# Separate normalised-row buffer for routing, with a later copy into the scatter rows and moved scatter waits

A Trainium2 kernel in raw Bass, reviewed for correctness before it was run.

## The reference

~~~python
import numpy as np
import jax
import jax.numpy as jnp
def _softmax(x, axis=-1):
    return jax.nn.softmax(x, axis=axis)
def _gelu(x):
    return jax.nn.gelu(x, approximate=True)
def _silu(x):
    return jax.nn.silu(x)
def _sigmoid(x):
    return jax.nn.sigmoid(x)
def _layernorm(x, axis=-1, eps=1e-05):
    m = jnp.mean(x, axis=axis, keepdims=True)
    v = jnp.var(x, axis=axis, keepdims=True)
    return (x - m) / jnp.sqrt(v + eps)
def _scatter_add(tgt, idx, src, axis=0):
    return tgt.at[idx].add(src)
def _segment_sum(src, seg, n):
    return jax.ops.segment_sum(src, seg, n)
kernel_name = 'mk_early_fusion_d1_tok_img768_r4_a693d9'
def setup_inputs(seed: int=0):
    np.random.seed(seed)
    _w = jnp.asarray
    def _rec_inputs():
        import jax
        import jax.numpy as jnp
        _rk = jax.random.key(seed)
        x = -0.000147625 + 0.999875 * jax.random.normal(jax.random.fold_in(_rk, 1), (64, 12, 224, 224), jnp.float32)
        txt = -0.0221329 + 10 * jax.random.normal(jax.random.fold_in(_rk, 2), (64, 32, 192), jnp.float32)
        return (x, txt)
    x, txt = _rec_inputs()
    def _L0_tok_setup():
        import jax, jax.numpy as jnp
        import numpy as np
        IMG = 224
        PATCH = 16
        EMBED = 192
        C = 12
        B = 64
        key = jax.random.key(seed)
        k1, k2 = jax.random.split(key)
        x = jax.random.normal(k1, (B, C, IMG, IMG), dtype=jnp.float32)
        channel_weights = jax.random.normal(k2, (C, EMBED), dtype=jnp.float32)
        return {'x': x, 'channel_weights': channel_weights}
    _L0_tok_all = _L0_tok_setup()
    _L0_tok_in = {k: v for k, v in _L0_tok_all.items() if k in ('channel_weights',)}
    del _L0_tok_all
    def _L0_attn_setup():
        import jax, jax.numpy as jnp
        import numpy as np
        N_HEAD = 12
        N_EMBD = 192
        BLOCK = 512
        THETA = 10000.0
        def _rope_tables(head_dim, end, theta=THETA):
            half = head_dim // 2
            freqs = 1.0 / theta ** (jnp.arange(0, head_dim, 2, dtype=jnp.float32) / head_dim)
            t = jnp.arange(end, dtype=jnp.float32)
            ang = jnp.outer(t, freqs)
            return (jnp.cos(ang), jnp.sin(ang))
        def _apply_rope(x, cos, sin):
            B, H, T, hd = x.shape
            xr = x.reshape(B, H, T, hd // 2, 2)
            x0, x1 = (xr[..., 0], xr[..., 1])
            c = cos[None, None, :T, :]
            s = sin[None, None, :T, :]
            o0 = x0 * c - x1 * s
            o1 = x0 * s + x1 * c
            return jnp.stack([o0, o1], axis=-1).reshape(B, H, T, hd)
        key = jax.random.key(seed)
        ks = jax.random.split(key, 9)
        B, T, C = (2, 512, N_EMBD)
        std = 0.02
        return {'x': jax.random.normal(ks[0], (B, T, C), jnp.float32), 'norm_scale': jnp.ones((C,), jnp.float32), 'norm_bias': jnp.zeros((C,), jnp.float32), 'W_attn': jax.random.normal(ks[1], (C, 3 * C), jnp.float32) * std, 'b_attn': jax.random.normal(ks[2], (3 * C,), jnp.float32) * std, 'W_proj': jax.random.normal(ks[3], (C, C), jnp.float32) * std, 'b_proj': jax.random.normal(ks[4], (C,), jnp.float32) * std, 'sinks': jax.random.normal(ks[5], (N_HEAD,), jnp.float32) * 0.5, 'rezero': jax.random.normal(ks[6], (1,), jnp.float32) * 0.1}
    _L0_attn_all = _L0_attn_setup()
    _L0_attn_in = {k: v for k, v in _L0_attn_all.items() if k in ('norm_scale', 'norm_bias', 'W_attn', 'b_attn', 'W_proj', 'b_proj', 'sinks', 'rezero')}
    del _L0_attn_all
    def _L0_ffn_setup():
        import jax, jax.numpy as jnp
        import numpy as np
        import math
        B, S, D = (4, 1024, 192)
        E = 8
        TOP_K = 2
        H = 512
        CAP_F = 1.25
        EPS = 1e-06
        ALPHA = 1.0
        key = jax.random.key(seed)
        k0, k1, k2, k3 = jax.random.split(key, 4)
        x = jax.random.normal(k0, (B, S, D), jnp.float32)
        gate_w = jax.random.normal(k1, (E, D), jnp.float32) * 0.02
        w13 = jax.random.normal(k2, (E, 2 * H, D), jnp.float32) * 0.02
        w2 = jax.random.normal(k3, (E, D, H), jnp.float32) * 0.02
        norm_w = jnp.ones((E, D), jnp.float32)
        return {'x': x, 'gate_w': gate_w, 'w13': w13, 'w2': w2, 'norm_w': norm_w}
    _L0_ffn_all = _L0_ffn_setup()
    _L0_ffn_in = {k: v for k, v in _L0_ffn_all.items() if k in ('gate_w', 'w13', 'w2', 'norm_w')}
    del _L0_ffn_all
    return {'x': x, 'txt': txt, 'L0_tok_channel_weights': _L0_tok_in['channel_weights'], 'L0_attn_norm_scale': _L0_attn_in['norm_scale'], 'L0_attn_norm_bias': _L0_attn_in['norm_bias'], 'L0_attn_W_attn': _L0_attn_in['W_attn'], 'L0_attn_b_attn': _L0_attn_in['b_attn'], 'L0_attn_W_proj': _L0_attn_in['W_proj'], 'L0_attn_b_proj': _L0_attn_in['b_proj'], 'L0_attn_sinks': _L0_attn_in['sinks'], 'L0_attn_rezero': _L0_attn_in['rezero'], 'L0_ffn_gate_w': _L0_ffn_in['gate_w'], 'L0_ffn_w13': _L0_ffn_in['w13'], 'L0_ffn_w2': _L0_ffn_in['w2'], 'L0_ffn_norm_w': _L0_ffn_in['norm_w']}
def reference(x, txt, L0_tok_channel_weights, L0_attn_norm_scale, L0_attn_norm_bias, L0_attn_W_attn, L0_attn_b_attn, L0_attn_W_proj, L0_attn_b_proj, L0_attn_sinks, L0_attn_rezero, L0_ffn_gate_w, L0_ffn_w13, L0_ffn_w2, L0_ffn_norm_w):
    import jax
    import jax.numpy as jnp
    def _L0_tok_ref(x, channel_weights):
        import jax, jax.numpy as jnp
        import numpy as np
        IMG = 224
        PATCH = 16
        EMBED = 192
        C = 12
        B = 64
        Bb, Cc, H, W = x.shape
        K = PATCH
        n = H // K
        pooled = x.reshape(Bb, Cc, n, K, n, K).sum(axis=(3, 5))
        out = jnp.einsum('bcij,ce->bije', pooled, channel_weights)
        return out.reshape(Bb, n * n, EMBED)
    def _L0_attn_ref(x, norm_scale, norm_bias, W_attn, b_attn, W_proj, b_proj, sinks, rezero):
        import jax, jax.numpy as jnp
        import numpy as np
        N_HEAD = 12
        N_EMBD = 192
        BLOCK = 512
        THETA = 10000.0
        def _rope_tables(head_dim, end, theta=THETA):
            half = head_dim // 2
            freqs = 1.0 / theta ** (jnp.arange(0, head_dim, 2, dtype=jnp.float32) / head_dim)
            t = jnp.arange(end, dtype=jnp.float32)
            ang = jnp.outer(t, freqs)
            return (jnp.cos(ang), jnp.sin(ang))
        def _apply_rope(x, cos, sin):
            B, H, T, hd = x.shape
            xr = x.reshape(B, H, T, hd // 2, 2)
            x0, x1 = (xr[..., 0], xr[..., 1])
            c = cos[None, None, :T, :]
            s = sin[None, None, :T, :]
            o0 = x0 * c - x1 * s
            o1 = x0 * s + x1 * c
            return jnp.stack([o0, o1], axis=-1).reshape(B, H, T, hd)
        B, T, C = x.shape
        H = N_HEAD
        hd = C // H
        xn = norm_scale * x + norm_bias
        qkv = xn @ W_attn + b_attn
        q, k, v = jnp.split(qkv, 3, axis=-1)
        q = q.reshape(B, T, H, hd).transpose(0, 2, 1, 3)
        k = k.reshape(B, T, H, hd).transpose(0, 2, 1, 3)
        v = v.reshape(B, T, H, hd).transpose(0, 2, 1, 3)
        cos, sin = _rope_tables(hd, T)
        q = _apply_rope(q, cos, sin)
        k = _apply_rope(k, cos, sin)
        scale = 1.0 / jnp.sqrt(jnp.float32(hd))
        att = jnp.einsum('bhqd,bhkd->bhqk', q, k) * scale
        causal = jnp.tril(jnp.ones((T, T), dtype=bool))
        att = jnp.where(causal[None, None], att, -jnp.inf)
        sink_col = jnp.broadcast_to(sinks.reshape(1, H, 1, 1), (B, H, T, 1))
        att = jnp.concatenate([sink_col, att], axis=-1)
        att = jax.nn.softmax(att, axis=-1)[..., 1:]
        y = jnp.einsum('bhqk,bhkd->bhqd', att, v)
        y = y.transpose(0, 2, 1, 3).reshape(B, T, C)
        y = (y @ W_proj + b_proj) * rezero
        return y
    def _L0_ffn_ref(x, gate_w, w13, w2, norm_w):
        import jax, jax.numpy as jnp
        import numpy as np
        import math
        B, S, D = (4, 1024, 192)
        E = 8
        TOP_K = 2
        H = 512
        CAP_F = 1.25
        EPS = 1e-06
        ALPHA = 1.0
        Bx, Sx, Dx = x.shape
        N = Bx * Sx
        cap = int(math.ceil(CAP_F * TOP_K * N / E))
        xf = x.reshape(N, Dx)
        logits = xf.astype(jnp.float32) @ gate_w.T
        probs = jax.nn.softmax(logits, axis=-1)
        top_p, top_i = jax.lax.top_k(probs, TOP_K)
        w = top_p / jnp.sum(top_p, axis=-1, keepdims=True)
        flat_e = top_i.reshape(-1)
        onehot = jax.nn.one_hot(flat_e, E, dtype=jnp.int32)
        pos = jnp.take_along_axis(jnp.cumsum(onehot, axis=0) - 1, flat_e[:, None], axis=1)[:, 0]
        keep = pos < cap
        didx = flat_e * cap + jnp.minimum(pos, cap - 1)
        safe = jnp.where(keep, didx, E * cap)
        x_rep = jnp.repeat(xf, TOP_K, axis=0)
        buf = jnp.zeros((E * cap + 1, Dx), x.dtype).at[safe].set(x_rep)
        buf = buf[:-1].reshape(E, cap, Dx)
        z = 2.0 * buf
        z = z * jax.lax.rsqrt(jnp.mean(z * z, axis=-1, keepdims=True) + EPS)
        z = z * norm_w[:, None, :]
        gu = jnp.einsum('ecd,ehd->ech', z, w13)
        g, u = jnp.split(gu, 2, axis=-1)
        y = buf + ALPHA * jnp.einsum('ech,edh->ecd', jax.nn.silu(g) * u, w2)
        y_tok = y.reshape(E * cap, Dx)[didx]
        cw = (w.reshape(-1) * keep.astype(w.dtype)).astype(x.dtype)
        out = (cw[:, None] * y_tok).reshape(N, TOP_K, Dx).sum(axis=1)
        return out.reshape(Bx, Sx, Dx)
    h = _L0_tok_ref(x, L0_tok_channel_weights)
    h = jnp.concatenate([h, txt], axis=1)
    h = h + _L0_attn_ref(_layernorm(h, axis=-1), L0_attn_norm_scale, L0_attn_norm_bias, L0_attn_W_attn, L0_attn_b_attn, L0_attn_W_proj, L0_attn_b_proj, L0_attn_sinks, L0_attn_rezero)
    h = h + _L0_ffn_ref(_layernorm(h, axis=-1), L0_ffn_gate_w, L0_ffn_w13, L0_ffn_w2, L0_ffn_norm_w)
    return h
_drawn_inputs = setup_inputs
def setup_inputs(seed=0):
    import zlib
    import numpy as np
    out = dict(_drawn_inputs(seed))
    spreads = {'L0_attn_norm_scale': (1.0, 0.6),
     'L0_attn_norm_bias': (0.0, 0.8),
     'L0_ffn_norm_w': (1.0, 0.6)}
    factors = {'L0_attn_W_attn': 8.0,
     'L0_attn_b_attn': 8.0,
     'L0_attn_W_proj': 8.0,
     'L0_attn_b_proj': 8.0,
     'L0_attn_sinks': 8.0,
     'L0_ffn_gate_w': 8.0,
     'L0_ffn_w13': 8.0,
     'L0_ffn_w2': 8.0}
    for name, (base, spread) in spreads.items():
        noise = np.random.default_rng([zlib.crc32(name.encode()), seed]).standard_normal(out[name].shape)
        drawn = base * np.exp(spread * noise) if base else spread * noise
        out[name] = jnp.asarray(drawn.astype(out[name].dtype))
    for name, factor in factors.items():
        out[name] = (out[name] * factor).astype(out[name].dtype)
    return out
~~~

## The kernel before

This version passed the check below.

Parts that the change does not touch are left out, as marked.

~~~python
import math
from contextlib import ExitStack
import numpy as np
import concourse.bass as bass
from concourse import mybir
IMG, PATCH, CH = 224, 16, 12
SIDE = IMG // PATCH
HALF = PATCH // 2
XP = CH * HALF
XF = 2 * IMG
BANDS = ((0, 5), (5, 10), (10, SIDE))
NG = len(BANDS)
D = 192
HEADS, HD = 12, 16
PAIRS = HEADS // 2
TOP = 2 * PAIRS + 2
TXT = 32
T = SIDE * SIDE + TXT
TT = T // 2
IMG1 = SIDE * SIDE - TT
C = D // 2
C1 = C + 1
E, TOPK, HID = 8, 2, 512
NEG = -1e30
FAR = 1 << 20
RW = 204
COL_W, COL_ID = D, D + E
LN_EPS, RMS_EPS = 1e-5, 1e-6
SUB = 4
ROWS = TT * SUB
# ... lines 31 to 76 left out
CONST_NAMES = ["cos", "sin", "ident", "mask_q0", "low", "sel", "split", "small",
# ... lines 78 to 92 left out
def build(nc, x, txt, chan_w, norm_scale, norm_bias, w_attn, b_attn, w_proj, b_proj, sinks,
# ... lines 94 to 96 left out
    ALU, ACT, AX = mybir.AluOpType, mybir.ActivationFunctionType, mybir.AxisListType
    B = x.shape[0]
    TOKENS = B * T
    CAP = capacity(TOKENS)
    SLOTS = E * CAP
    FILLS = CAP // T
    TILES = CAP // ROWS
    assert FILLS * T == CAP and TILES * ROWS == CAP and TILES % 2 == 0 and B % 2 == 0
    assert CAP % (2 * T) == 0
    moe_rows = nc.dram_tensor("moe_rows", [SLOTS + 2 * ROWS, RW], fp32).ap()
    ctx = ExitStack()
    with ctx:
        def sb(name, shape, dt=fp32):
            return ctx.enter_context(nc.sbuf_tensor(name, shape, dt))
        def sem(name):
            return ctx.enter_context(nc.semaphore(name))
        bank = [ctx.enter_context(nc.psum_tensor(f"bank{i}", [128, 512], fp32)) for i in range(8)]
# ... lines 114 to 151 left out
        xn_t = sb("xn_t", [C1, 2, T])
        rot_c = sb("rot_c", [TT, 2, 2 * D])
        rot_s = sb("rot_s", [TT, 2, 2 * D])
        b_row, b_fold = (r[0:1, :, :].rearrange("p t n -> p (t n)")[:, 0:3 * D] for r in (rot_c, rot_s))
        qk = sb("qk", [TT, 2, 2 * HEADS, 4, HD], fp32r)
        val = [sb(f"val{i}", [TT + 1, 2, HEADS, 32]) for i in range(2)]
        pieces = sb("pieces", [128, 16 * HID + 4 * ROWS], fp32r)
        QF, KF = HEADS * T, PAIRS * 2 * (TT + 1)
        assert 2 * (QF + KF) <= 16 * HID + 4 * ROWS
        q_t = [pieces[:, QF * i:QF * (i + 1)].rearrange("p (a n) -> p a n", a=HEADS) for i in range(2)]
        k_t = [pieces[:, 2 * QF + KF * i:2 * QF + KF * (i + 1)].rearrange("p (a t n) -> p a t n", a=PAIRS, t=2)
               for i in range(2)]
        top = sb("top", [TT, 2, HEADS])
        shift = sb("shift", [TT, 2, 2, TOP])
        shift_hi = sb("shift_hi", [TOP, 2, 2, TT], fp32r)
        shift_t = sb("shift_t", [128, 2, 3, TT], fp32r)
        prob = sb("prob", [128, HEADS * T])
        staging, start = {}, 0
        for name, rows, width in (("mask_q0", TT, 4 * TT), ("low", 128, 3 * TT), ("sel", 128, HEADS * (TT + 1)),
                                  ("before", TT, TT), ("sink_col", 128, HEADS)):
            staging[name] = prob[0:rows, start:start + width]
            start += width
        prob0 = prob[0:TT + 1, :].rearrange("p (a n) -> p a n", a=HEADS)
        prob1 = sb("prob1", [TT, HEADS, TT])
        y_t = sb("y_t", [128, 3, T])
        rden = sb("rden", [TT, 2, HEADS])
        yn = sb("yn", [TT, 2, 2, C1])
        yn_t = sb("yn_t", [C1, 2, T])
        h2 = [sb(f"h2_{i}", [TT, 2, D]) for i in range(2)]
        st2 = sb("st2", [TT, 2, 6])
        mv2 = sb("mv2", [TT, 2, 2])
        rstd2 = sb("rstd2", [TT, 2])
        scaled2 = sb("scaled2", [TT, 2])
        shifted2 = sb("shifted2", [TT, 2])
        var2 = sb("var2", [TT, 2])
        row = [sb(f"row{i}", [TT, 2, RW]) for i in range(2)]
        xf_t = sb("xf_t", [C, 2, T])
        best = sb("best", [TT, 2, 8])
        best_i = sb("best_i", [TT, 2, 8], u32)
        best_f = bank[7][0:TT, 32:36]
        place = bank[7][0:TT, 48:48 + 2 * E].rearrange("p (t e) -> p t e", t=2)
        gexp = sb("gexp", [TT, 2])
        gden = sb("gden", [TT, 2])
        gw = bank[7][0:TT, 36:40]
        hot = sb("hot", [TT, 2, 2, E])
        counts = [sb(f"counts{i}", [TT, 3, E], bf16) for i in range(2)]
        seen, hot_sum = ([c[:, rows, :] for c in counts] for rows in (0, slice(1, 3)))
        over = sb("over", [TT, 2, E])
        pick = sb("pick", [TT, 2, 2, E])
        wpick = sb("wpick", [TT, 2, 2, E])
        slot_f = sb("slot_f", [TT, 4])
        slot = [sb(f"slot{i}", [TT, 4], u32) for i in range(2)]
        token = sb("token", [TT, 2])
        taken = 0
        def view(parts, a, b):
            nonlocal taken
            taken += a * b
            assert taken <= 2 * SIDE * XF
            return arena[0:parts, taken - a * b:taken].rearrange("p (a b) -> p a b", a=a)
        w_raw = view(128, 2, 2 * HID)
        xr = [view(TT, SUB, RW) for _ in range(2)]
        z = view(TT, SUB, 256)
        act_g = view(128, 2, ROWS)
        hid = view(128, 4, ROWS)
        xw = view(TT, SUB, D)
        ys = [view(TT, SUB, D) for _ in range(2)]
        nw = sb("nw", [128, 2])
        w_dn2 = [sb(f"w_dn2_{i}", [128, 4, 2, D], fp32r) for i in range(2)]
        hid2 = sb("hid2", [128, 4, 2, ROWS], fp32r)
        w_hi, w_lo = ([pieces[:, 4 * HID * i:4 * HID * (i + 1)].rearrange("p (a n) -> p a n", a=2) for i in pair]
                      for pair in ((0, 1), (2, 3)))
        w_dn = [prob[:, 4 * D * i:4 * D * (i + 1)].rearrange("p (j n) -> p j n", j=4) for i in range(2)]
        sq = prob[0:TT, 8 * D:(8 + SUB) * D].rearrange("p (s n) -> p s n", s=SUB)
# ... lines 225 to 241 left out
        h2_stored = [sem(f"h2_stored{i}") for i in range(2)]
        scattered = [sem(f"scattered{i}") for i in range(2)]
        spare_set = sem("spare_set")
        x_folded = sem("x_folded")
        x_pooled = sem("x_pooled")
        h_summed = sem("h_summed")
        h_copied = sem("h_copied")
        h_kept = sem("h_kept")
        ln1_step, ln1_done = sem("ln1_step"), sem("ln1_done")
        xn_turned, xn_ready = sem("xn_turned"), sem("xn_ready")
        qk_made = [sem(f"qk_made{t}") for t in range(2)]
        v_made, v_ready = sem("v_made"), sem("v_ready")
        qk_read = [sem(f"qk_read{t}") for t in range(2)]
        qk_rotated = [sem(f"qk_rotated{t}") for t in range(2)]
        qk_high = [sem(f"qk_high{t}") for t in range(2)]
        qk_low = [sem(f"qk_low{t}") for t in range(2)]
        qk_turned = [sem(f"qk_turned{k}") for k in range(6)]
        qk_placed = [sem(f"qk_placed{k}") for k in range(6)]
        scored = [sem(f"scored{k}") for k in range(9)]
        maxed = [sem(f"maxed{k}") for k in range(9)]
        shift_made = sem("shift_made")
        shift_turned, shift_rounded, shift_ready = (sem(n) for n in ("shift_turned", "shift_rounded", "shift_ready"))
        scored_t = [sem(f"scored_t{k}") for k in range(9)]
        probed = [sem(f"probed{k}") for k in range(9)]
        attended = [sem(f"attended{g}") for g in range(3)]
        y_copied = sem("y_copied")
        y_turned = [sem(f"y_turned{t}") for t in range(2)]
        den_ready = sem("den_ready")
        y_normed = sem("y_normed")
        yn_turned, yn_ready = sem("yn_turned"), sem("yn_ready")
        projected, h2_made = sem("projected"), sem("h2_made")
        ln2_step, ln2_done = sem("ln2_step"), sem("ln2_done")
        xf_turned, xf_ready = sem("xf_turned"), sem("xf_ready")
        gated, ranked, gate_exp = (sem(n) for n in ("gated", "ranked", "gate_exp"))
        indexed = sem("indexed")
        hots_summed, ranks_made = sem("hots_summed"), sem("ranks_made")
        route_step = sem("route_step")
        weights_made, row_whole = sem("weights_made"), sem("row_whole")
        seen_counted = sem("seen_counted")
        routed = sem("routed")
        w_loaded = sem("w_loaded")
        w_rounded = sem("w_rounded")
        w_split = sem("w_split")
        rows_loaded = [sem(f"rows_loaded{i}") for i in range(2)]
        squared, rms_sum, rms_made, z_scaled, z_made = (sem(n) for n in ("squared", "rms_sum", "rms_made", "z_scaled", "z_made"))
        za_turned, zb_turned = sem("za_turned"), sem("zb_turned")
        za_rounded, zb_rounded = sem("za_rounded"), sem("zb_rounded")
        za_split, zb_split = sem("za_split"), sem("zb_split")
        gate_up = sem("gate_up")
        silued = sem("silued")
        hid_made, hid_high, hid_low = sem("hid_made"), sem("hid_high"), sem("hid_low")
        down = sem("down")
        numbered, x_weighted, y_weighted = sem("numbered"), sem("x_weighted"), sem("y_weighted")
        added = [sem(f"added{i}") for i in range(2)]
        N_SMALL = 23
        def setup_sync(sp):
            for dst, src in (
                (cos[:, :, :], const["cos"]), (sin[:, :, :], const["sin"]), (ident[:, :], const["ident"]),
                (split[:, :], const["split"]), (small[:, :], const["small"]),
                (filler[:, :, :, :], const["filler"]),
                (scale_col[:, :], norm_scale.rearrange("(c p) -> p c", p=C)),
                (bias_col[:, :], norm_bias.rearrange("(c p) -> p c", p=C)),
                (w_qkv[0:C, :, :], w_attn.rearrange("(c p) n -> p c n", p=C)),
                (b_row, b_attn.rearrange("(a n) -> a n", a=1)),
                (rez[:, :], rezero.rearrange("(a n) -> a n", a=1).to_broadcast([C1, 1])),
                (sink_tok[:, 0, :], sinks.rearrange("(a n) -> a n", a=1).to_broadcast([TT, HEADS])),
                (sink_tok[:, 1, :], sinks.rearrange("(a n) -> a n", a=1).to_broadcast([TT, HEADS])),
                (gate[:, :, :], gate_t.rearrange("(c p) n -> p c n", p=C)),
            ):
                with nc.allow_non_contiguous_dma(reason="columns of a few vectors"):
                    sp.dma_start(dst, src).then_inc(loaded, 16)
            sp.dma_start(chan[:, :], chan_w.unsqueeze(0).to_broadcast([HALF, CH, D])).then_inc(loaded, 16)
            for name in ("mask_q0", "low", "sel", "before"):
                src = const[name]
                if len(src.shape) == 3:
# ... lines 317 to 349 left out
        def store_h2(sp, at):
            sp.wait_ge(h2_made, at.b + 1)
            sp.dma_start(out_b[at.b, :, :, :], h2[at.par][:, :, :]).then_inc(h2_stored[at.par], 16)
        def setup_vector(dve):
            n = 0
# ... lines 355 to 363 left out
            for tile in (w_qkv[C:C1, :, :], pieces[:, 0:2 * QF].bitcast(fp32), k_t[0][:, :, :, TT:TT + 1].bitcast(fp32), k_t[1][:, :, :, TT:TT + 1].bitcast(fp32),
                         shift[:, :, :, :], counts[0][:, :, :], counts[1][:, :, :], val[0][:, :, :, :], val[1][:, :, :, :], row[0][:, :, :],
                         row[1][:, :, :]):
                nc.vector.memset(tile, 0.0)
            done(nc.vector.memset(ones[:, :], 1.0))
# ... lines 369 to 413 left out
        ROUTE = 9
        RING = [({"S": "score_t", "C": "score", "T": "turn"}[item[0]], int(item[1])) for item in
                "S0 C0 S1 C1 S2 C2 S3 C3 S4 C4 S5 C5 S6 S7 C6 S8 C7 C8 T0 T1 T2 T3 T4 T5".split()]
        TURNS = (0, 3, 1, 4, 2, 5)
# ... lines 418 to 451 left out
        def place_q(act, at, r):
# ... lines 453 to 457 left out
            for side in range(2):
                lo = slice(64 * side, 64 * side + 64)
                dst = q_t[at.par][lo, :, :].rearrange("p (a s) n -> p a s n", s=2)[:, 2 * k:2 * k + 2, side, :]
                ins = nc.scalar.activation(dst, src[lo, 0:4 * TT].rearrange("p (a n) -> p a n", a=2), ACT.Copy)
            ins.then_inc(qk_placed[r], 1)
        def place_k(dve, at, r):
# ... lines 464 to 508 left out
            ins.then_inc(y_normed, 1)
        def residual(dve, at):
            n = at.b + 1
            dve.wait_ge(projected, n)
            dve.wait_ge(h_kept, n)
            wait(dve, ln2_done, at.b - 1)
            wait(dve, h2_stored[at.par], 16 * at.half)
            nc.vector.tensor_tensor(h2[at.par][:, :, :], bank[5][0:TT, 0:2 * D].rearrange("p (t n) -> p t n", t=2),
                                    h_keep[at.par][:, :, :], ALU.add).then_inc(h2_made, 1)
        def norm2_stats(dve, at):
            dve.wait_ge(h2_made, at.b + 1)
            row_stats(dve, at, h2[at.par], norm2)
        def choose(dve, at):
            n = at.b + 1
            hold(dve, gated, n, held)
            for t in range(2):
                ins = nc.vector.max(best[:, t, :], bank[7][0:TT, E * t:E * (t + 1)])
            ins.then_inc(ranked, 1)
            hold(dve, ranked, n, held)
            for t in range(2):
                ins = nc.vector.max_index(best_i[:, t, :], best[:, t, :], bank[7][0:TT, E * t:E * (t + 1)])
            ins.then_inc(indexed, 1)
            dve.wait_ge(indexed, n)
            nc.vector.tensor_copy(best_f.rearrange("p (t k) -> p t k", t=2), best_i[:, :, 0:2]).then_inc(route_step, 1)
            dve.wait_ge(route_step, ROUTE * at.b + 1)
            nc.vector.tensor_tensor(hot[:, :, :, :].rearrange("p t k e -> p (t k) e"),
                                    small[0:TT, E:2 * E].unsqueeze(1).to_broadcast([TT, 4, E]),
                                    best_f.unsqueeze(2).to_broadcast([TT, 4, E]),
                                    ALU.is_equal).then_inc(route_step, 1)
            dve.wait_ge(route_step, ROUTE * at.b + 2)
            wait(dve, seen_counted, at.b)
            with nc.allow_low_precision(reason="whole numbers up to 128"):
                nc.vector.tensor_reduce(hot_sum[at.par], hot[:, :, :, :].rearrange("p t k e -> p t e k"), AX.X, ALU.add).then_inc(hots_summed, 1)
        def weigh(dve, at):
            n = at.b + 1
            first, second = (gw.rearrange("p (t k) -> p t k", t=2)[:, :, i] for i in range(2))
            dve.wait_ge(gate_exp, n)
            dve.wait_ge(ranks_made, n)
            nc.vector.tensor_scalar(gden[:, :], gexp[:, :], 1.0, None, ALU.add).then_inc(route_step, 1)
            dve.wait_ge(route_step, ROUTE * at.b + 7)
            nc.vector.reciprocal(first, gden[:, :]).then_inc(route_step, 1)
            dve.wait_ge(route_step, ROUTE * at.b + 8)
            nc.vector.tensor_tensor(second, gexp[:, :], first, ALU.mult).then_inc(weights_made, 1)
            dve.wait_ge(weights_made, n)
            nc.vector.tensor_tensor(wpick[:, :, :, :].rearrange("p t k e -> p (t k) e"), hot[:, :, :, :].rearrange("p t k e -> p (t k) e"),
                                    gw.unsqueeze(2).to_broadcast([TT, 4, E]), ALU.mult).then_inc(route_step, 1)
            dve.wait_ge(route_step, ROUTE * at.b + 9)
            nc.vector.tensor_reduce(row[at.par][:, :, COL_W:COL_W + E], wpick[:, :, :, :].rearrange("p t k e -> p t e k"), AX.X, ALU.add)
            nc.vector.tensor_copy(row[at.par][:, :, COL_ID:COL_ID + 1].bitcast(u32).rearrange("p a b -> p (a b)"),
                                  token[:, :]).then_inc(row_whole, 1)
            dve.wait_ge(row_whole, n)
            nc.vector.tensor_scalar(token[:, :], token[:, :], float(T), None, ALU.add)
        def assign(dve, at):
            n = at.b + 1
            dve.wait_ge(ranks_made, n)
            ranks = bank[7][0:TT, 0:2 * E].rearrange("p (t e) -> p t e", t=2)
            nc.vector.tensor_scalar(over[:, :, :], ranks, float(CAP), float(FAR), ALU.is_ge, ALU.mult).then_inc(route_step, 1)
            dve.wait_ge(route_step, ROUTE * at.b + 3)
            nc.vector.tensor_tensor(place, ranks, over[:, :, :], ALU.add).then_inc(route_step, 1)
            dve.wait_ge(route_step, ROUTE * at.b + 4)
            nc.vector.tensor_tensor(pick[:, :, :, :], hot[:, :, :, :],
                                    place.unsqueeze(2).to_broadcast([TT, 2, 2, E]), ALU.mult).then_inc(route_step, 1)
            dve.wait_ge(route_step, ROUTE * at.b + 5)
            nc.vector.tensor_reduce(slot_f[:, :], pick[:, :, :, :].rearrange("p t k e -> p (t k) e"), AX.X,
                                    ALU.add).then_inc(route_step, 1)
            dve.wait_ge(route_step, ROUTE * at.b + 6)
            nc.vector.scalar_tensor_tensor(out=slot[at.par][:, :], in0=best_f, scalar=float(CAP), in1=slot_f[:, :],
                                           op0=ALU.mult, op1=ALU.add).then_inc(routed, 1)
            with nc.allow_low_precision(reason="whole numbers up to 128"):
                nc.vector.tensor_reduce(seen[1 - at.par], counts[at.par][:, :, :].rearrange("p r e -> p e r"), AX.X, ALU.add).then_inc(seen_counted, 1)
        def fold_image(pool, at, g):
            pool.wait_ge(x_loaded[at.par], 16 * HALF * (at.half + 1))
            lo, hi = BANDS[g]
# ... lines 582 to 603 left out
            pool.wait_ge(qk_high[t], at.b + 1)
            for hi, lo, of, first in piece_views(t):
                ins = nc.gpsimd.tensor_tensor(lo, of, first.bitcast(fp32), ALU.subtract)
            ins.then_inc(qk_low[t], 1)
        def piece_views(t):
            for side in range(2):
                heads = slice(HEADS * side, HEADS * (side + 1))
                of = rot_c[:, t, D * side:D * (side + 1)].rearrange("p (a k) -> p a k", k=HD)
                of, first = (v.unsqueeze(2).to_broadcast([TT, HEADS, 2, HD]) for v in (of, qk[:, t, heads, 0, :]))
                if side == 0:
                    parts = qk[:, t, heads, :, :].rearrange("p a (c s) k -> p a s c k", s=2)
                else:
                    parts = qk[:, t, heads, :, :].rearrange("p a (s c) k -> p a s c k", s=2)
                yield parts[:, :, 0, :, :], parts[:, :, 1, :, :], of, first
        def high_parts(act, at, t):
            act.wait_ge(qk_rotated[t], at.b + 1)
            wait(act, qk_turned[5], at.b)
            for hi, lo, of, first in piece_views(t):
                ins = nc.scalar.activation(hi, of, ACT.Copy)
            ins.then_inc(qk_high[t], 1)
        def copy_h(act, at):
            n = at.b + 1
            act.wait_ge(h_summed, n)
            wait(act, ln1_done, at.b - 1)
            wait(act, h_kept, at.b - 1)
            nc.scalar.activation(h[at.par][:, 0, :], bank[6][0:TT, 0:D], ACT.Copy)
            nc.scalar.activation(h[at.par][0:IMG1, 1, :], bank[6][0:IMG1, D:2 * D], ACT.Copy).then_inc(h_copied, 1)
        def norm1_apply(act, at):
            act.wait_ge(ln1_step, 6 * (at.b + 1))
            wait(act, xn_turned, at.b)
            for t in range(2):
                ins = nc.scalar.activation(xn[:, t, :, 0:C], h[at.par][:, t, :].rearrange("p (c k) -> p c k", c=2),
                                           ACT.Identity, scale=rstd1[:, t:t + 1], bias=shifted1[:, t:t + 1])
            ins.then_inc(ln1_done, 1)
        def norm2_apply(act, at):
            act.wait_ge(ln2_step, 6 * (at.b + 1))
            wait(act, scattered[at.par], 64 * at.half)
            for t in range(2):
                ins = nc.scalar.activation(row[at.par][:, t, 0:D], h2[at.par][:, t, :], ACT.Identity,
                                           scale=rstd2[:, t:t + 1], bias=shifted2[:, t:t + 1])
            ins.then_inc(ln2_done, 1)
        def keep_h(act, at):
            act.wait_ge(h_copied, at.b + 1)
            act.wait_ge(txt_loaded[at.par], 16 * (at.half + 1))
            wait(act, h2_made, at.b - 1)
            nc.scalar.activation(h_keep[at.par][:, :, :], h[at.par][:, :, :], ACT.Copy).then_inc(h_kept, 1)
        def copy_xn(act, at):
            act.wait_ge(xn_turned, at.b + 1)
            wait(act, v_made, at.b)
            nc.scalar.activation(xn_t[:, :, :], bank[6][0:C1, 0:2 * T].rearrange("p (c n) -> p c n", c=2),
                                 ACT.Copy).then_inc(xn_ready, 1)
        def copy_v(act, at):
            act.wait_ge(v_made, at.b + 1)
            wait(act, attended[2], at.b - 1)
            nc.scalar.activation(val[at.par][0:TT, :, :, 0:HD].rearrange("p t a k -> p (t a) k"),
                                 bank[6][0:TT, 0:2 * D].rearrange("p (a k) -> p a k", k=HD), ACT.Copy).then_inc(v_ready, 1)
        def round_shift(act, at):
            act.wait_ge(shift_turned, at.b + 1)
            wait(act, shift_ready, at.b)
            nc.scalar.activation(shift_hi[:, :, :, :].rearrange("p g t n -> p (g t n)"), bank[7][0:TOP, 0:4 * TT],
                                 ACT.Copy).then_inc(shift_rounded, 1)
        def exp_scores(act, at, k):
            g, m = divmod(k, 3)
            act.wait_ge(scored_t[k], at.b + 1)
            if m == 0:
                wait(act, attended[g], at.b)
            src = bank[bank_of("score_t", k)]
            if m < 2:
                p = 2 * g + m
                nc.scalar.activation(prob0[:, 2 * p:2 * p + 2, :], src[0:TT + 1, 0:2 * T].rearrange("p (a n) -> p a n", a=2),
                                     ACT.Exp, scale=0.25).then_inc(probed[k], 1)
            else:
                nc.scalar.activation(prob1[:, 4 * g:4 * g + 4, :], src[0:TT, 0:4 * TT].rearrange("p (a n) -> p a n", a=4),
                                     ACT.Exp, scale=0.25).then_inc(probed[k], 1)
        def copy_y(act, at):
            act.wait_ge(attended[2], at.b + 1)
            wait(act, y_turned[1], at.b)
            nc.scalar.activation(y_t[:, 0:2, :], bank[4][:, 0:2 * T].rearrange("p (a n) -> p a n", a=2), ACT.Copy)
            nc.scalar.activation(y_t[:, 2, :], bank[5][:, 0:T], ACT.Copy).then_inc(y_copied, 1)
        def copy_yn(act, at):
            act.wait_ge(yn_turned, at.b + 1)
            wait(act, projected, at.b)
            nc.scalar.activation(yn_t[:, :, :], bank[4][0:C1, 0:2 * T].rearrange("p (c n) -> p c n", c=2),
                                 ACT.Copy).then_inc(yn_ready, 1)
        def copy_xf(act, at):
            act.wait_ge(xf_turned, at.b + 1)
            wait(act, gated, at.b)
            nc.scalar.activation(xf_t[:, :, :], bank[7][0:C, 0:2 * T].rearrange("p (c n) -> p c n", c=2),
                                 ACT.Copy).then_inc(xf_ready, 1)
        def exp_gap(act, at):
            act.wait_ge(ranked, at.b + 1)
# ... lines 695 to 824 left out
                hh = 4 * g + a
                nc.tensor.matmul(dst[32 * a:32 * a + 32, :], val[at.par][:, 0, hh, :], prob0[:, hh, :], start=True, stop=False,
                                 skip_group_check=True)
                ins = nc.tensor.matmul(dst[32 * a:32 * a + 32, TT:T], val[at.par][0:TT, 1, hh, :], prob1[:, hh, :], start=False,
                                       stop=True, skip_group_check=True)
            ins.then_inc(attended[g], 1)
        def after(at, n=1):
            return min(at.b + 1 + n, B) if isinstance(at.b, int) else at.b + 1 + n
        def turn_y(pe, at, t):
            n = at.b + 1
            if t == 0:
                pe.wait_ge(y_copied, n)
            for g in range(3):
                ins = nc.tensor.transpose(bank[4 + t][0:TT, 128 * g:128 * (g + 1)], y_t[:, g, TT * t:TT * (t + 1)], ident[:, :])
            ins.then_inc(y_turned[t], 1)
        def turn_yn(pe, at):
            n = at.b + 1
            pe.wait_ge(y_normed, 2 * n)
            for c in range(2):
                for t in range(2):
                    ins = nc.tensor.transpose(bank[4][0:C1, T * c + TT * t:T * c + TT * (t + 1)], yn[:, t, c, :], ident[0:TT, 0:TT])
            ins.then_inc(yn_turned, 1)
        def project(pe, at):
            n = at.b + 1
            pe.wait_ge(yn_ready, n)
            for t in range(2):
                for c in range(2):
                    ins = nc.tensor.matmul(bank[5][0:TT, D * t:D * (t + 1)], yn_t[:, c, TT * t:TT * (t + 1)], w_out[:, c, :],
                                           start=(c == 0), stop=(c == 1))
            ins.then_inc(projected, 1)
        def turn_xf(pe, at):
            n = at.b + 1
            pe.wait_ge(ln2_done, n)
            pe.wait_ge(shift_ready, after(at))
            for c in range(2):
                for t in range(2):
                    ins = nc.tensor.transpose(bank[7][0:C, T * c + TT * t:T * c + TT * (t + 1)], row[at.par][:, t, C * c:C * (c + 1)],
                                              ident[0:TT, 0:TT])
            ins.then_inc(xf_turned, 1)
        def gate_logits(pe, at):
            n = at.b + 1
            pe.wait_ge(xf_ready, n)
            for t in range(2):
                for c in range(2):
                    ins = nc.tensor.matmul(bank[7][0:TT, E * t:E * (t + 1)], xf_t[:, c, TT * t:TT * (t + 1)], gate[:, c, :],
                                           start=(c == 0), stop=(c == 1))
            ins.then_inc(gated, 1)
        def rank(pe, at):
            n = at.b + 1
            pe.wait_ge(hots_summed, n)
            wait(pe, seen_counted, at.b)
            first, second = bank[7][0:TT, 0:E], bank[7][0:TT, E:2 * E]
            nc.tensor.matmul(first, before[:, :], hot_sum[at.par][:, 0, :], start=True, stop=False)
            nc.tensor.matmul(first, ones[:, :], seen[at.par], start=False, stop=True)
            nc.tensor.matmul(second, before[:, :], hot_sum[at.par][:, 1, :], start=True, stop=False)
            nc.tensor.matmul(second, ones[:, :], hot_sum[at.par][:, 0, :], start=False, stop=False)
            nc.tensor.matmul(second, ones[:, :], seen[at.par], start=False, stop=True).then_inc(ranks_made, 1)
        def step_tensor(pe, p, a, m, t, z):
            def ring(items):
                for c, k in items.split():
                    if c == "S" and t:
                        score_t(pe, a, m, t, int(k))
                    elif c == "C" and m:
                        score(pe, a, m, t, int(k))
                    elif c == "T" and a:
                        turn_qk(pe, a, m, t, int(k))
            ring("S0 C0")
            if z:
                project(pe, z)
            ring("S1 C1 S2 C2")
            if a:
                turn_xn(pe, a)
            ring("S3")
# ... lines 898 to 923 left out
            if t:
                turn_y(pe, t, 0)
                turn_y(pe, t, 1)
            ring("T3 T4 T5")
            if p:
                sum_channels(pe, p)
            if t:
                turn_yn(pe, t)
        def step_scalar(act, p, a, m, t, z):
            def exps(items):
                for k in items.split():
                    if t:
                        exp_scores(act, t, int(k))
            exps("0")
            if a:
                norm1_apply(act, a)
            exps("1 2")
            if a:
                copy_xn(act, a)
            exps("3")
            if z:
                norm2_apply(act, z)
            exps("4")
            if z:
                copy_xf(act, z)
            if a:
                high_parts(act, a, 0)
            if m:
                keep_h(act, m)
            exps("5")
            if z:
                exp_gap(act, z)
            exps("6")
            if a:
                high_parts(act, a, 1)
            exps("7 8")
            if a:
                place_q(act, a, 0)
            if t:
                copy_y(act, t)
            if m:
                round_shift(act, m)
            if a:
                place_q(act, a, 2)
                copy_v(act, a)
                place_q(act, a, 4)
            if p:
                copy_h(act, p)
            if t:
                copy_yn(act, t)
        def step_vector(dve, p, a, m, t, z):
            def maxima(items):
                for k in items.split():
                    if m:
                        max_scores(dve, m, int(k))
            if a:
                norm1_stats(dve, a)
            maxima("0")
            if z:
                residual(dve, z)
                norm2_stats(dve, z)
            maxima("1 2")
            if p:
                pool_image(dve, p, 0)
            if a:
                rotate(dve, a, 0)
            maxima("3")
            if p:
                pool_image(dve, p, 1)
            if a:
                rotate(dve, a, 1)
            maxima("4 5")
            if z:
# ... lines 997 to 1018 left out
        PEEL = 6
# ... lines 1020 to 1057 left out
                    inverse_std(pool, a, norm1)
                if p:
                    fold_image(pool, p, 0)
                if z:
                    inverse_std(pool, z, norm2)
                if p:
                    fold_image(pool, p, 1)
                if a:
                    add_rotation(pool, a, 0)
                    add_rotation(pool, a, 1)
                    low_parts(pool, a, 0)
                    low_parts(pool, a, 1)
                if p:
                    fold_image(pool, p, 2)
                if gone:
                    scatter_waits(pool, gone, fill)
                if known is not None and known >= B:
                    scatter_waits(pool, z, fill)
            for i in range(PEEL):
                one(i // 2, i % 2, i)
            with pool.Fori(PEEL // 2, FILLS // 2) as half:
                one(half, 0, fill=True)
                one(half, 1, fill=True)
            with pool.Fori(FILLS // 2, B // 2) as half:
                one(half, 0, fill=False)
                one(half, 1, fill=False)
            for i in range(B, B + 4):
                one(i // 2, i % 2, i)
        def scatter_waits(pool, z, fill):
            if fill or (fill is None and z.b < FILLS):
                pool.wait_ge(filled[z.par], 16 * (z.half + 1))
            else:
                pool.wait_ge(filled[z.par], 16 * (FILLS // 2))
            scatter_rows(pool, z)
        def scatter_rows(pool, at):
            pool.wait_ge(row_whole, at.b + 1)
            hold(pool, routed, at.b + 1, held)
            for t in range(2):
                for k in range(TOPK):
                    nc.gpsimd.indirect_dma_start(
                        out=moe_rows[0:SLOTS, :],
                        out_offset=bass.IndirectOffsetOnAxis(ap=slot[at.par][:, 2 * t + k:2 * t + k + 1], axis=0),
                        in_=row[at.par][:, t, :], in_offset=None, bounds_check=SLOTS - 1, oob_is_err=False,
                    ).then_inc(scattered[at.par], 16)
        rows_n = moe_rows.rearrange("(n p s) w -> n p s w", p=TT, s=SUB)
        def load_expert(sp, e, par):
            for dst, src in ((w_raw[:, 0, :], w13_t[e, 0:128, :]), (w_raw[0:64, 1, :], w13_t[e, 128:D, :]),
                             (w_raw[64:128, 1, :], w13_t[e, 128:D, :]),
                             (nw[:, 0:1], norm_w_t[e, 0:128, :]), (nw[0:64, 1:2], norm_w_t[e, 128:D, :]),
                             (nw[64:128, 1:2], norm_w_t[e, 128:D, :]),
                             (w_dn[par][:, :, :], w2_t[e, :, :].rearrange("(j p) n -> p j n", p=128))):
                sp.dma_start(dst, src).then_inc(w_loaded, 16)
        def load_rows(sp, n, par):
            sp.dma_start(xr[par][:, :, :], rows_n[n, :, :, :]).then_inc(rows_loaded[par], 16)
        WP = 6
        def weight_piece(par, i):
            if i < 4:
                c, cols = i // 2, slice(HID * (i % 2), HID * (i % 2 + 1))
                return w_raw[:, c, cols], w_hi[par][:, c, cols], w_lo[par][:, c, cols], nw[:, c:c + 1]
            js = slice(2 * (i - 4), 2 * (i - 4) + 2)
            return w_dn[par][:, js, :], w_dn2[par][:, js, 0, :], w_dn2[par][:, js, 1, :], None
        def round_expert(act, e, par, i):
            if i == 0:
                act.wait_ge(w_loaded, 112 * (e + 1))
                wait(act, down, TILES * (e - 1))
                if isinstance(e, int) and e == 0:
                    act.wait_ge(scored_t[8], B)
            raw, hi, _, scale = weight_piece(par, i)
            if scale is None:
                ins = nc.scalar.activation(hi, raw, ACT.Copy)
            else:
                ins = nc.scalar.activation(hi, raw, ACT.Copy, scale=scale)
            ins.then_inc(w_rounded, 1)
        def split_expert(dve, e, par, i):
# ... lines 1132 to 1139 left out
        PIECES = ((0, 1), (2, 3), (4,), (5,))
# ... lines 1141 to 1167 left out
        def weigh_x(act, n, par):
            act.wait_ge(numbered, n + 1)
            wait(act, y_weighted, n)
            for s in range(SUB):
                ins = nc.scalar.activation(xw[:, s, :], xr[par][:, s, 0:D], ACT.Copy, scale=w_slot[par][:, s:s + 1])
            ins.then_inc(x_weighted, 1)
        def turn_z(pe, n):
# ... lines 1175 to 1183 left out
        def round_za(act, n):
            act.wait_ge(za_turned, n + 1)
            nc.scalar.activation(za_hi[:, :], bank[4][:, 0:ROWS], ACT.Copy).then_inc(za_rounded, 1)
        def round_zb(act, n):
            act.wait_ge(zb_turned, n + 1)
            nc.scalar.activation(zb_hi[:, :], bank[5][:, 0:ROWS], ACT.Copy).then_inc(zb_rounded, 1)
        def split_za(dve, n):
            dve.wait_ge(za_rounded, n + 1)
# ... lines 1192 to 1225 left out
        def high_hid(act, n, j):
            act.wait_ge(hid_made, 4 * n + j + 1)
            if j == 0:
                wait(act, down, n)
            nc.scalar.activation(hid2[:, j, 0, :], hid[:, j, :], ACT.Copy).then_inc(hid_high, 1)
        def low_hid(dve, n, j):
            dve.wait_ge(hid_high, 4 * n + j + 1)
# ... lines 1233 to 1268 left out
        PT = TILES // 2
# ... lines 1270 to 1293 left out
        def _(sp):
# ... lines 1295 to 1299 left out
            for par in range(2):
                sp.wait_ge(scattered[par], 64 * (B // 2))
            for par in range(2):
                load_rows(sp, par, par)
# ... lines 1304 to 1407 left out
def kernel(**inputs):
# ... lines 1409 to 1431 left out
    for name, a in list(arrays.items()) + [("const_" + k, v) for k, v in fixed.items()]:
        a = np.ascontiguousarray(a)
        feeds[f"in_{name}"] = a
        aps[name] = nc.dram_tensor(f"in_{name}", a.shape, mybir.dt.from_np(a.dtype), kind="ExternalInput").ap()
    out = nc.dram_tensor("out", [tokens + ROWS, D], mybir.dt.float32, kind="ExternalOutput").ap()
# ... lines 1437 to 1440 left out
~~~

## The change

The second layer norm used to write its result straight into the double-buffered scatter row, so the routing chain could not start until the scatter from two images earlier had finished. The change writes the result to a new buffer `xf`, feeds the gate transposes from it, and copies it into `row` later in the scalar step with `fill_row`. The wait on `scattered` moves to the writers of `row`, namely `fill_row` and `weigh`. A new semaphore `row_filled` tells the scatter that the data columns are in place.

~~~diff
--- before.py
+++ after.py
@@ -184,8 +184,9 @@
         scaled2 = sb("scaled2", [TT, 2])
         shifted2 = sb("shifted2", [TT, 2])
         var2 = sb("var2", [TT, 2])
         row = [sb(f"row{i}", [TT, 2, RW]) for i in range(2)]
+        xf = sb("xf", [TT, 2, D])
         xf_t = sb("xf_t", [C, 2, T])
         best = sb("best", [TT, 2, 8])
         best_i = sb("best_i", [TT, 2, 8], u32)
         best_f = bank[7][0:TT, 32:36]
@@ -276,8 +277,9 @@
         indexed = sem("indexed")
         hots_summed, ranks_made = sem("hots_summed"), sem("ranks_made")
         route_step = sem("route_step")
         weights_made, row_whole = sem("weights_made"), sem("row_whole")
+        row_filled = sem("row_filled")
         seen_counted = sem("seen_counted")
         routed = sem("routed")
         w_loaded = sem("w_loaded")
         w_rounded = sem("w_rounded")
@@ -541,8 +543,9 @@
                 nc.vector.tensor_reduce(hot_sum[at.par], hot[:, :, :, :].rearrange("p t k e -> p t e k"), AX.X, ALU.add).then_inc(hots_summed, 1)
         def weigh(dve, at):
             n = at.b + 1
             first, second = (gw.rearrange("p (t k) -> p t k", t=2)[:, :, i] for i in range(2))
+            wait(dve, scattered[at.par], 64 * at.half)
             dve.wait_ge(gate_exp, n)
             dve.wait_ge(ranks_made, n)
             nc.vector.tensor_scalar(gden[:, :], gexp[:, :], 1.0, None, ALU.add).then_inc(route_step, 1)
             dve.wait_ge(route_step, ROUTE * at.b + 7)
@@ -636,13 +639,16 @@
                                            ACT.Identity, scale=rstd1[:, t:t + 1], bias=shifted1[:, t:t + 1])
             ins.then_inc(ln1_done, 1)
         def norm2_apply(act, at):
             act.wait_ge(ln2_step, 6 * (at.b + 1))
-            wait(act, scattered[at.par], 64 * at.half)
+            wait(act, xf_turned, at.b)
             for t in range(2):
-                ins = nc.scalar.activation(row[at.par][:, t, 0:D], h2[at.par][:, t, :], ACT.Identity,
+                ins = nc.scalar.activation(xf[:, t, :], h2[at.par][:, t, :], ACT.Identity,
                                            scale=rstd2[:, t:t + 1], bias=shifted2[:, t:t + 1])
             ins.then_inc(ln2_done, 1)
+        def fill_row(act, at):
+            wait(act, scattered[at.par], 64 * at.half)
+            nc.scalar.activation(row[at.par][:, :, 0:D], xf[:, :, :], ACT.Copy).then_inc(row_filled, 1)
         def keep_h(act, at):
             act.wait_ge(h_copied, at.b + 1)
             act.wait_ge(txt_loaded[at.par], 16 * (at.half + 1))
             wait(act, h2_made, at.b - 1)
@@ -857,9 +863,9 @@
             pe.wait_ge(ln2_done, n)
             pe.wait_ge(shift_ready, after(at))
             for c in range(2):
                 for t in range(2):
-                    ins = nc.tensor.transpose(bank[7][0:C, T * c + TT * t:T * c + TT * (t + 1)], row[at.par][:, t, C * c:C * (c + 1)],
+                    ins = nc.tensor.transpose(bank[7][0:C, T * c + TT * t:T * c + TT * (t + 1)], xf[:, t, C * c:C * (c + 1)],
                                               ident[0:TT, 0:TT])
             ins.then_inc(xf_turned, 1)
         def gate_logits(pe, at):
             n = at.b + 1
@@ -956,8 +962,10 @@
             exps("6")
             if a:
                 high_parts(act, a, 1)
             exps("7 8")
+            if z:
+                fill_row(act, z)
             if a:
                 place_q(act, a, 0)
             if t:
                 copy_y(act, t)
@@ -1090,8 +1098,9 @@
                 pool.wait_ge(filled[z.par], 16 * (FILLS // 2))
             scatter_rows(pool, z)
         def scatter_rows(pool, at):
             pool.wait_ge(row_whole, at.b + 1)
+            pool.wait_ge(row_filled, at.b + 1)
             hold(pool, routed, at.b + 1, held)
             for t in range(2):
                 for k in range(TOPK):
                     nc.gpsimd.indirect_dma_start(
~~~

## The check

The check is the build for the chip, then a run in the instruction-level simulator with its race detector on. The run must end, and the outputs must be finite and agree with the reference within bounds. The ways it can end:

A. it passes
B. a data race: two accesses to the same memory (SBUF, PSUM or DRAM) that nothing orders, a PSUM bank conflict among them
C. a semaphore race: a wait that different increments can meet, or an increment or clear that is not ordered with a wait and can change what the wait sees
D. deadlock or hang: instructions wait on each other for ever, whether the build finds the cycle, the simulator stops, or the run times out
E. NaN or inf turns up in an output or on the way
F. wrong values: finite, but they differ from the reference by more than the check allows
G. a read of memory that was never written or still holds another tile's data, or an access out of bounds
H. the build refuses the kernel: no space, an operand or instruction that the hardware rules do not allow, or a check of the builder such as low-precision accumulation
I. the chip stops the program with an error

## The review, before the run

**Old ordering.** `norm2_apply` waited on `scattered[at.par]` for `64 * at.half`. Everything downstream inherited that wait: `ln2_done`, `turn_xf`, `copy_xf`, `gate_logits`, `choose`, `rank`, `assign`, `weigh`. Anything a scatter reads and that chain rewrites must now be covered some other way.

**`row[par]`, columns 0:D.** `fill_row` writes them after its own wait on `scattered`. The scatter reads them after `pool.wait_ge(row_filled, at.b + 1)`. Safe.

**`row[par]`, weight and id columns.** `weigh` now begins with `wait(dve, scattered[at.par], 64 * at.half)`, and the scatter waits on `row_whole`. Padding columns keep the setup memset. Safe.

**`slot[par]`, the place that deserves the least trust.** Four indirect DMAs of image b-2 take their offsets from `slot[at.par][:, 2 * t + k:...]`. Image b rewrites that buffer in `assign` with `out=slot[at.par][:, :]`.
- The `route_step` numbers fix the vector order. `choose` makes 1 and 2, `assign` makes 3 to 6, and `weigh` makes 7 to 9. So `assign(b)` runs before the new wait at the head of `weigh(b)`.
- `weigh(b-1)` waits on the other parity at `64 * ((b-1)//2)`, which reaches only image b-3.
- `fill_row(b)` waits for the right count, but it sits after `exps("7 8")`. `assign` waits on `ranks_made`, which does not come from it. Later scalar work reaches the tensor engine through `turn_y` and the last turns. The routing up to `assign` must have left bank 7 before the shift transposes that appear to precede those.
- Therefore nothing visible makes `assign(b)` wait for completion of scatter(b-2). The first exposed image is b = 2.

**What could still save `slot`.** Pool issues scatter(b-2), as `gone`, at the end of the step before `inverse_std(pool, z, norm2)` for image b. That call leads to `ln2_step`, which `norm2_apply` awaits, so the issue precedes the write. The Trainium skill's DMA page says Q7 cores build the descriptors of GpSimd DMAs. If the detector books the offset read to the Pool instruction, the order holds. If it counts the offsets as read until the DMA's semaphore fires, this is a race. Issue order is not completion.

**`xf`, read after write on the scalar engine.** `fill_row` has no direct wait on `ln2_done`. Earlier in the same step `copy_xf` waits on `xf_turned` at b+1, and `turn_xf` waited on `ln2_done`. Safe.

**`xf`, rewrite by the next image.** The transposes are covered by `wait(act, xf_turned, at.b)`. The earlier `fill_row(b-1)` precedes `copy_yn(b)` in scalar order. `copy_yn(b)` feeds `project`, `residual` and the statistics, then `ln2_step`, which `norm2_apply(b)` awaits. Safe with a single buffer, including the tail, because t is one image ahead whenever another z follows.

**Counts.** Each image adds 4 × 16 = 64 to its parity's semaphore. Scatter(b) cannot start until both `fill_row(b)` and `weigh(b)` have passed their waits, so no later increment can satisfy them early. `row_filled` rises once per image, and the scatter waits for b+1.

**Deadlock.** `weigh(b)` and `fill_row(b)` need scatter(b-2), issued at the end of Pool's previous step from values made a step earlier. In the tail, Pool waits for `row_filled` of the current z after its other work. No cycle found.

**Space.** `xf` adds 2 × 192 × 4 = 1536 bytes per partition. `pieces` alone takes 40064 and the arena view 50176, so the total is well filled. The hidden allocations prevent an exact sum.

**Reads, shapes, numerics.** `norm2_apply` fills all of `xf` before any read. The copy is fp32 `[114, 2, 192]` into a strided row of the same shape. Values are unchanged.

Chances: A 33, B 51, C 3, D 3, E 0, F 2, G 1, H 7, I 0.

Forecast: B.

## The result

The version failed with a data race.

~~~text
RaceCondition: Single-core race (core 0)
WRITE(slot0) without proper synchronization with prior op READ(slot0) that updates scattered0 to 16, but this WRITE only waited on scattered0 >= 0.
Prior Instruction I-1086 :  PL DMACopy out=[dt.float32@moe_rows_set:[[204, 36480], [1, 204]]] in=[dt.float32@row0_set:[[408, 114], [1, 204]], dt.uint32@slot0_set:[[4, 114], [1, 1]], R[Pool_val_36479_1084]] queue=qPoolDynamic mode=Copy oob_is_err=False cce_op=AluOpType.bypass single_packet=False ant_dge_precooked=False  update:S[scattered0]+=16
Current Instruction I-2864 : DVE TensorScalarPtr wait:S[route_step]>=R[DVE_tmp_2861] out=[dt.uint32@slot0_set:[[4, 114], [1, 4]]] in=[dt.float32@bank7_set+32:[[512, 114], [1, 4]], 4560, dt.float32@slot_f_set:[[4, 114], [1, 4]]] op0=AluOpType.mult reverse0=False op1=AluOpType.add reverse1=False apply_transpose=False is_tensor_scalar_addr=False is_scalar_tensor_tensor=True is_tensor_tensor_scan=False negate_second_output=False  update:S[routed]++1
~~~

## Why

**The fault.** The change takes the scatter wait off the only path that protected `slot`, and puts it back only for `row`.

Each scatter DMA reads two SBUF buffers: the data in `row[at.par]` and the offsets in `slot[at.par][:, 2 * t + k:2 * t + k + 1]`. The tool lists both as inputs, `row0_set` and `slot0_set`. Both buffers alternate by image parity, so image b reuses what the scatter of image b-2 read.

Before the change, `norm2_apply` held `wait(act, scattered[at.par], 64 * at.half)`. `ln2_done`, the transposes, the gate, the ranks and finally `assign` all came after it. That one wait covered the data columns of `row` directly, and its weight and id columns and `slot` through the chain.

After the change, `norm2_apply` waits on `xf_turned` instead. The scatter wait reappears in two places, neither ahead of the slot write:
- `fill_row`, on the scalar engine, whose result only the scatter waits for through `row_filled`.
- The head of `weigh`, on the vector engine. The `route_step` numbers put `assign` (3 to 6) before `weigh` (7 to 9), so this wait comes after `out=slot[at.par][:, :]` of the same image.

**How the message arises.** The prior read takes `scattered0` to 16. The semaphore gains 16 per DMA and 64 per even image, so this is the first DMA of image 0, with t = 0 and k = 0. Its offset operand `[[4, 114], [1, 1]]` is column 0 of `slot0`, which agrees.

The current instruction is the `scalar_tensor_tensor` of `assign`: factor 4560, output `slot0_set`, update of `routed`. It belongs to image 2. Image 0's own slot write precedes its scatter through `routed`. By image 4 the vector engine would already have waited for `scattered0` at 64, in `weigh` of image 2. For image 2 nothing had been waited for, hence `scattered0 >= 0`. The needed value is 64 * 1 = 64.

As far as the printed part of Pool's step shows, the earlier scatter is issued before image 2's routing can run, but issue did not satisfy the detector. It counts the offset read as open until the DMA raises its semaphore.

**Repair.** No repaired version is shown. The smallest one moves a single line from the head of `weigh` to just before the slot write in `assign`:

~~~python
wait(dve, scattered[at.par], 64 * at.half)
nc.vector.scalar_tensor_tensor(out=slot[at.par][:, :], ...
~~~

Not run. It orders the slot write after all four DMAs of image b-2, so it is a real ordering. `weigh` follows on the same engine, so its writes to `row` stay covered. The old version passed with this wait on the scalar engine and the slot write on the vector engine, so the detector follows such chains.

The moved wait should not close a cycle, because scatter b-2 needs nothing from the routing of image b and, as far as the printed code shows, is issued before the statistics of image b on Pool; the old version also put this wait ahead of `assign`. `norm2_apply`, the gate and `choose` keep their earlier start.

`xf`, `row_filled`, the copy in `fill_row` and the new source in `turn_xf` do not touch `slot`.

**Not settled.** The tool reports one pair. `slot1` has the same gap at image 3 by the same code, but no message shows it. Nothing shows whether anything else fails once this race is gone.

## On a chip

Not settled: the Trainium skill's DMA page says Q7 cores build the descriptors for DMAs issued from GpSimd, but does not say when an indirect DMA's offsets are last read. If any were still unread when image 2 overwrote `slot0`, rows of image 0 could go to the wrong slots of `moe_rows` or be dropped by the bounds check, which is set not to raise an error. If all are read before Pool's next work completes, the existing issue order may happen to protect them.

## The review in hindsight

The review was right in letter, buffer and image. The deciding step was to list everything the removed wait had covered, rather than only what the change re-covered: "Anything a scatter reads and that chain rewrites must now be covered some other way." That led to `slot`, which the change never mentions.

It then used the `route_step` numbering to show that "`assign(b)` runs before the new wait at the head of `weigh(b)`", and ruled out `weigh(b-1)` by parity and count. It named b = 2 as the first exposed image, which the tool's `scattered0` values confirm.

It left one question open: whether the offset read ends at issue or at the DMA's semaphore. The message answers this for the detector, and the review had both outcomes worked out. No real flaw shows in the part that decided the forecast.

## What to carry to other kernels

When a wait is moved later in a pipeline, list every buffer the old position protected, including those reached only through a chain of other semaphores, and find the new wait for each. An indirect DMA reads its offset buffer as well as its data, and the race detector here held that read open until the DMA's completion semaphore. A wait in a later routine of the same engine does nothing for a write that an earlier routine makes in the same pass, so fix the order of the routines from their step numbers before trusting it.
